# A change to a kernel

A Trainium2 kernel in raw Bass. Each change is traced through the code before it is run; then its result is given, and at the end why.

## The inputs

From the reference program:

~~~python
kernel_name = 'mk_xattn_ffn_d2_seqx_r8_1f17cd'
~~~

The reference program's inputs, by name, type and shape:

~~~text
x: float32 [8, 128, 512]
ctx_4096: float32 [8, 128, 512]
mask_1x1xSxS2_ff0: float32 [1, 1, 128, 128]
L0_xattn_Wq: float32 [512, 512]
L0_xattn_bq: float32 [512]
L0_xattn_Wk: float32 [512, 512]
L0_xattn_bk: float32 [512]
L0_ffn_W: float32 [512, 512]
L0_ffn_b: float32 [512]
L0_ffn_A: float32 [64, 512]
L0_ffn_B: float32 [512, 64]
L0_ffn_gate_w: float32 [4, 512]
L0_ffn_gate_b: float32 [4]
L1_xattn_q_proj_w: float32 [4096, 512]
L1_xattn_k_proj_w: float32 [1024, 512]
L1_xattn_v_proj_w: float32 [1024, 512]
L1_xattn_o_proj_w: float32 [512, 4096]
L1_xattn_q_norm_w: float32 [128]
L1_xattn_k_norm_w: float32 [128]
L1_ffn_gate_w: int32 [512, 1792]
L1_ffn_gate_z: int32 [4, 1792]
L1_ffn_gate_s: float32 [4, 1792]
L1_ffn_up_w: int32 [512, 1792]
L1_ffn_up_z: int32 [4, 1792]
L1_ffn_up_s: float32 [4, 1792]
L1_ffn_down_w: int32 [1792, 512]
L1_ffn_down_z: int32 [14, 512]
L1_ffn_down_s: float32 [14, 512]
~~~

## The kernel

This version passes the check below. Parts that the changes do not touch are left out, as marked.

~~~python
from contextlib import ExitStack
import concourse.bass as bass
from concourse import mybir
F32 = mybir.dt.float32
F32R = mybir.dt.float32r
I32 = mybir.dt.int32
ALU = mybir.AluOpType
ACT = mybir.ActivationFunctionType
AX_X = mybir.AxisListType.X
P = 128
T = 8
HALF = T // 2
D = 512
KT = D // P
TOK = T * P
NKV = 8
REP = 4
RANKS = (8, 16, 32, 64)
RMAX = RANKS[-1]
NR = len(RANKS)
# ... lines 21 to 35 left out
BODY = 2 * T
DRAIN = STEPS - 7
TURNED = STEPS - 3
def cross_attention_ffn(nc, x, ctx, ctxT, wk0, wq0, bqk, wkey, wffn, wval, agT, bTb, gate_b, norm_w, mask,
                        wqo, ffn_w, ffn_z, ffn_s, out):
    with ExitStack() as stack:
        def sb(name, shape, dt=F32):
            return stack.enter_context(nc.sbuf_tensor(name, shape, dt))
        def sem(name):
            return stack.enter_context(nc.semaphore(name))
        resid = sb("resid", [P, T, D])
        xnT_hi = sb("xnT_hi", [P, KT, TOK], F32R)
        xnT_lo = sb("xnT_lo", [P, KT, TOK], F32R)
        split = sb("split", [P, 4, 2 * KT * D], F32R)
        kv = sb("kv", [P, 2 * T * KT * 2 * P])
# ... lines 51 to 55 left out
        probT_hi = sb("probT_hi", [P, D], F32R)
        probT_lo = sb("probT_lo", [P, D], F32R)
        aoT_hi = sb("aoT_hi", [P, D], F32R)
        aoT_lo = sb("aoT_lo", [P, D], F32R)
        vcur_hi = sb("vcur_hi", [P, P], F32R)
        vcur_lo = sb("vcur_lo", [P, P], F32R)
        ident = sb("ident", [P, P])
# ... lines 63 to 69 left out
        gb = sb("gb", [P, NR])
        gds = sb("gds", [P, UNITS, 3 * KT])
        gu_s = sb("gu_s", [P, 2, 2 * KT])
        down_s = sb("down_s", [P, 2, KT])
        st = sb("st", [P, T, 6])
        mv = sb("mv", [P, T, 2])
        veps = sb("veps", [P, T])
        rstd = sb("rstd", [P, T])
        ssq = sb("ssq", [P, 2, REP])
        msq = sb("msq", [P, 2, REP])
        rms = sb("rms", [P, 4, REP])
        nmax = sb("nmax", [P, T])
        rsum = sb("rsum", [P, T])
        rinv = sb("rinv", [P, T])
        sc = sb("sc", [P, T, NR])
        pmax = sb("pmax", [P, T, NR])
        ind = sb("ind", [P, T, NR - 1])
        scr = nc.dram_tensor("block_bounce", (2, KT, 32, KT, 2 * P), F32, kind="Internal").ap()
        key_scr = nc.dram_tensor("key_bounce", (4, KT, 32, KT, P), F32, kind="Internal").ap()
        norm = tb[:].rearrange("p (a n) -> p a n", a=2)
        score, sq = land[:, 0, 0:D], land[:, 0, D:2 * D]
        def raw_slot(i):
            return raw[:, i, :] if i < 2 else land[:, 1, (i - 2) * D:(i - 1) * D]
        QUART = KT * TOK
        q0T = kv[:, 0:QUART].rearrange("p (m n) -> p m n", m=KT)
        k0T = kv[:, QUART:2 * QUART].rearrange("p (m n) -> p m n", m=KT)
# ... lines 96 to 106 stand in the diff
        def key_columns(pr, e, t):
            cols = kv[:, bass.ds(pr * 2 * TOK + t * 2 * P, 2 * P)]
            return cols.rearrange("p (b c) -> p b c", b=KT)[:, :, e * 32:(e + 1) * 32]
        val = kv[:, 2 * QUART:4 * QUART]
        UW = 3 * D
        GATE, UP, DOWN = (slice(k * D, (k + 1) * D) for k in range(3))
        def unit_raw(par, which):
            a = (2 * par + which) * UW
            return kv[:, a:a + UW]
        def gated(par):
            a = 4 * UW + par * TOK
            return kv[:, a:a + TOK]
        accT = kv[:, 2 * QUART:3 * QUART].rearrange("p (c n) -> p c n", c=KT)
        upped, tmp_a, tmp_b, tmp_c = (kv[:, 3 * QUART + k * TOK:3 * QUART + (k + 1) * TOK] for k in range(4))
        hidden = tb[:]
        def unit_w(par, part):
            return split[:, 1 - par, part * D:(part + 1) * D]
        def unit_h(par, part):
            a = (2 * par + part) * TOK
            return split[:, 2:4, :].rearrange("p b n -> p (b n)")[:, a:a + TOK]
        def wbuf(b, part):
            return split[:, b, part * KT * D:(part + 1) * KT * D].rearrange("p (m n) -> p m n", m=KT)
        def ctxT_half(h, part):
# ... lines 130 to 135 left out
        DENSE_BANK = (0, 1, 2, 3, 6, 7, 0, 1)
# ... lines 137 to 139 left out
        def attended(i, part):
            if i > DRAIN and i % 2 == 0:
                return spare(part * D, D)
            return (aoT_hi, aoT_lo)[part][:]
        def probs(i, part):
            if i > DRAIN + 2 and i % 2 == 0:
                return spare((2 + part) * D, D)
            return (probT_hi, probT_lo)[part][:]
# ... lines 148 to 176 left out
        def chunk_raw(c):
            if c < FIRST:
                return kv[:, 3 * QUART + c * D:3 * QUART + (c + 1) * D]
            return raw_slot(c % RING)
        p0T = (headT, prob)
        def as32(ap):
            return ap.bitcast(F32)
        def heads(ap):
            return ap.rearrange("p (h n) -> p h n", h=REP)
        def over(col, n):
            return col.unsqueeze(2).to_broadcast([P, col.shape[1], n])
        def tile(t):
            return slice(t * P, (t + 1) * P)
        def ln_buf(k, t):
            if k == 0:
                return (headT[:], score, prob[:], sq)[t % HALF]
            return kv[:, 2 * QUART + t * D:2 * QUART + (t + 1) * D] if k == 3 else (headT, score)[t % 2][:]
# ... lines 194 to 213 left out
        bank = [pair[i // 2][:, i % 2 * D:(i % 2 + 1) * D] for i in range(8)]
# ... lines 215 to 219 left out
        s_lora = sem("lora_loaded")
# ... lines 221 to 233 left out
        s_xt = sem("ln_transposed")
        s_xhi = sem("ln_hi")
        s_xlo = sem("ln_lo")
        s_kq = sem("kq0_product")
        s_kqe = sem("kq0_copied")
        s_sc0 = sem("scores0")
        s_mx0 = sem("max0")
        s_nm0 = sem("negmax0")
        s_ex0 = sem("exp0")
        s_ri0 = sem("rinv0")
        s_pt0 = sem("probs0_transposed")
        s_pe0 = sem("probs0_copied")
        s_pv0 = sem("pv0")
        s_at0 = sem("attended0")
        s_ka = sem("key_product")
        s_ks = sem("key_squares")
        s_km = sem("key_meansq")
        s_kr = sem("key_rms")
        s_kn = sem("key_normed")
        s_kt = sem("key_blocks_turned")
        s_kw = [sem("key_blocks_written0"), sem("key_blocks_written1")]
        s_kl = [sem("key_landed0"), sem("key_landed1")]
# ... lines 256 to 263 stand in the diff
        s_ve1 = sem("value_copied")
        s_a = sem("q_product")
        s_sq = sem("q_squares")
        s_ms = sem("q_meansq")
        s_rr = sem("q_rms")
        s_tq = sem("q_blocks_turned")
        s_tp = sem("prob_blocks_turned")
        s_qt = sem("q_copied")
        s_bw = sem("blocks_written")
        s_br = sem("blocks_landed")
        s_c = sem("scores")
        s_sm = sem("masked")
        s_mx = sem("negmax")
        s_ex = sem("exp")
        s_ri = sem("rinv")
        s_pn = sem("probs_normed")
        s_pt = sem("probs_hi")
        s_ptl = sem("probs_lo")
        s_vh = sem("step_values_hi")
        s_vl = sem("step_values_lo")
        s_e = sem("pv")
        s_ah = sem("attended_hi")
        s_al = sem("attended_lo")
# ... lines 287 to 374 left out
        def half(h):
            return slice(h * D, (h + 1) * D)
# ... lines 377 to 387 left out
        def _(sp):
            def load(c, src):
                if c >= FIRST + RING:
                    lo_done(sp, c - RING)
                sp.dma_start(chunk_raw(c), src).then_inc(s_first[c] if c < FIRST else s_raw[c % RING], 16)
            for k in range(KT):
                load(3 * k, wk0[k])
                for h in range(2):
                    load(3 * k + 1 + h, ctxT[k, :, h * D:(h + 1) * D])
            for h in range(2):
                tiles = slice(HALF * h, HALF * (h + 1))
                sp.dma_start(resid[:, tiles, :], x[tiles].rearrange("b p d -> p b d")).then_inc(s_x[h], 16)
                if h == 0:
                    for dst, src in ((bias, bqk), (nw, norm_w), (mask_sb, mask), (gb, gate_b.to_broadcast([P, NR])),
                                     (gds, ffn_s)):
                        sp.dma_start(dst[:], src).then_inc(s_small, 16)
            def weights(first, end):
                for c in range(first, end):
                    w, c0 = [(w, c0) for w, c0 in ((wq0, WQ0), (wkey, WKEY), (wffn, WFFN), (wval, WVAL))
                             if c >= c0][-1]
                    load(c, w[c - c0])
            for c in range(WQ0, WFFN):
                weights(c, c + 1)
                if c == WKEY - 1:
                    sp.dma_start(ctxn, ctx.rearrange("b p d -> p b d")).then_inc(s_ctxn, 16)
# ... lines 413 to 419 stand in the diff
                    sp.wait_ge(s_kl[m % 2], 32 * (m // 2 - 1))
                for quad in range(KT):
                    sp.dma_start(key_scr[m % 4][:, :, quad, :].rearrange("d e c -> e d c"),
                                 turned(m)[32 * quad:32 * (quad + 1), :].rearrange("e (d c) -> e d c", d=KT))\
                        .then_inc(s_kw[m % 2], 16)
            def key_read(m):
                sp.wait_ge(s_kw[m % 2], 16 * KT * (m // 2 + 1))
                for e in range(2):
                    sp.dma_start(key_tile(m, e), key_scr[m % 4].rearrange("d e b c -> (d e) b c")[:, :, e * 64:(e + 1) * 64])\
                        .then_inc(s_kl[m % 2], 16)
            key_write(0)
            key_write(1)
            key_read(0)
            for m in range(3, 2 * T + 2):
                if m <= 2 * T:
                    key_write(m - 1)
                key_read(m - 2)
                if 4 <= m < 4 + KT:
                    weights(WFFN + m - 4, WFFN + m - 3)
                if T + 4 <= m < T + 4 + KT:
                    weights(WVAL + m - T - 4, WVAL + m - T - 3)
            weights(WVAL + KT, WGRP)
            for k in range(KT):
                load(WGRP + k, wqo[k])
            def group_chunk(n):
                lo_done(sp, WGRP + n - (2 if n >= KT + 2 else KT))
                sp.dma_start(raw[:, n % 2, :], wqo[n]).then_inc(s_wq[n % 2], 16)
            def bounce_columns(c):
                return slice(0 if c < STEPS else P, 2 * P if c >= PLAG else P)
            def bounce_write(c):
                cols = bounce_columns(c)
                if c < STEPS:
                    sp.wait_ge(s_tq, c + 1)
                if c >= PLAG:
                    sp.wait_ge(s_tp, c - PLAG + 1)
                if c >= 2:
                    sp.wait_ge(s_br, 16 * (c - 1))
                for quad in range(KT):
                    rows = slice(32 * quad, 32 * (quad + 1))
                    sp.dma_start(scr[c % 2][:, :, quad, cols].rearrange("d e c -> e d c"),
                                 tb[rows, :].rearrange("e (d c) -> e d c", d=KT)[:, :, cols]).then_inc(s_bw, 16)
            def bounce_read(c):
                cols = bounce_columns(c)
                sp.wait_ge(s_bw, 16 * KT * (c + 1))
                if c >= 2:
                    sp.wait_ge(s_qt, min(c - 1, STEPS))
                if c >= PLAG + 2:
                    sp.wait_ge(s_ptl, c - PLAG - 1)
                sp.dma_start(land[:, c % 2, :].rearrange("p (b c) -> p b c", b=KT)[:, :, cols],
                             scr[c % 2].rearrange("d e b c -> (d e) b c")[:, :, cols]).then_inc(s_br, 16)
# ... lines 470 to 483 left out
            def load_part(i, par, which):
                src = (ffn_w[i], ffn_z[bass.ds(i, 1), :].to_broadcast([P, UW]))[which]
                sp.dma_start(unit_raw(par, which).bitcast(I32), src).then_inc(s_uw[par], 16)
            for j in range(-LEAD, STEPS - 2):
                step(j)
                if j in FIRST_UNITS:
                    par, which = FIRST_UNITS[j]
                    sp.wait_ge(s_c, BODY * -(-(par + 1) * 2 * UW // (2 * TOK)))
                    load_part(par, par, which)
            with sp.Fori(0, UNITS // 2 - 1) as p:
                for u in range(2):
                    sp.wait_ge(s_uu, 2 * p + u + 1)
                    sp.wait_ge(s_ud, 2 * p + u + 1)
                    for which in range(2):
                        load_part(2 * p + u + 2, u, which)
            for t in range(T):
                by_pool = sum(k <= t for k in OUT_POOL)
                if t in OUT_POOL:
                    sp.wait_ge(s_po, by_pool)
                else:
                    sp.wait_ge(s_add, DONE + t + 1 - by_pool)
                sp.dma_start(out[t], resid[:, t, :]).then_inc(s_out, 16)
            sp.wait_ge(s_out, 16 * T)
        @block.gpsimd
        def _(pool):
            pool.memset(ident[:], 0.0).then_inc(s_const, 1)
# ... lines 510 to 513 left out
            pool.affine_select(out=ident[:], in_=ident[:], compare_op=ALU.not_equal, fill=1.0, base=0,
                               pattern=[[-1, P]], channel_multiplier=1).then_inc(s_const, 1)
            pool.wait_ge(s_const, 5)
            def lo(c, n=None):
                pool.wait_ge(s_hi, (c if n is None else n) + 1)
                pool.tensor_tensor(chunk_dst(c, 1), chunk_raw(c), as32(chunk_dst(c, 0)),
                                   ALU.subtract).then_inc(s_lo, 1)
            def ln_rstd(k, h):
                n = 2 * k + h
                first, end = LN_GROUPS[h] if k == 3 else (HALF * h, HALF * (h + 1))
                cols, size = slice(first, end), end - first
                pool.wait_ge(s_ag, T * k + end)
                pool.tensor_tensor(veps[:, cols], mv[:, cols, 1], eps[:, 0:size], ALU.add).then_inc(s_ve, 1)
                pool.wait_ge(s_ve, n + 1)
                pool.tensor_tensor(rstd[:, cols], veps[:, cols], mhalf[:, 0:size], ALU.pow).then_inc(s_rstd, 1)
            def rms_of(par, n, s_in, s_mid, s_done):
                pool.wait_ge(s_in, n)
                pool.tensor_tensor(msq[:, par, :], ssq[:, par, :], eps[:, 0:REP], ALU.add).then_inc(s_mid, 1)
                pool.wait_ge(s_mid, n)
                pool.tensor_tensor(rms[:, (n - 1) % 4, :], msq[:, par, :], mhalf[:, 0:REP], ALU.pow).then_inc(s_done, 1)
            for k in range(KT):
                lo(3 * k)
            ln_rstd(0, 0)
            for c in range(WQ0, WQ0 + 2):
                lo(c)
            ln_rstd(0, 1)
            for c in range(WQ0 + 2, WFFN):
                lo(c)
            for m in range(2 * T):
# ... lines 543 to 548 stand in the diff
                lo(c)
            for h in range(2):
                ln_rstd(2, h)
            for c in range(WGRP, WGRP + KT):
                lo(c)
            def sub(i, p, cols, done):
                n, par = unit_at(p, i), i % 2
                turn = n // 2 if p is None else p + i // 2
                zero = unit_raw(par, 1)[:, cols].bitcast(I32)
                pool.wait_ge(s_uw[par], 32 * (turn + 1))
                pool.tensor_tensor(zero, unit_raw(par, 0)[:, cols].bitcast(I32), zero, ALU.subtract).then_inc(done, 1)
            def sub_gate(i, p):
                sub(i, p, GATE, s_sg)
            def sub_up(i, p):
                sub(i, p, UP, s_su)
            def sub_down(i, p):
                sub(i, p, DOWN, s_sd)
            def hidden_lo(i, p):
                n, par = unit_at(p, i), i % 2
                pool.wait_ge(s_hh, n + 1)
                pool.tensor_tensor(unit_h(par, 1), hidden, as32(unit_h(par, 0)), ALU.subtract).then_inc(s_hl, 1)
            def add_down(i, p, c):
                n = unit_at(p, i)
# ... lines 572 to 589 left out
            def weight_lo(n, p):
                pool.wait_ge(s_wh, at(p, n) - KT + 1)
                pool.tensor_tensor(chunk_dst(WGRP + n, 1), raw[:, n % 2, :], as32(chunk_dst(WGRP + n, 0)),
                                   ALU.subtract).then_inc(s_lo, 1)
            def step(j, p):
                def valid(k):
                    return 0 <= k and (p is not None or k < STEPS)
                if valid(j + 3):
                    i = j + 3
                    pool.wait_ge(s_ri, at(p, i) + 1)
                    pool.tensor_tensor(heads(prob[:]), heads(prob[:]), over(rinv[:, 0:REP], P), ALU.mult)\
# ... lines 601 to 614 left out
                if valid(j + 2):
# ... lines 616 to 618 left out
                    pool.tensor_tensor(vcur_lo[:], val[:, bass.ds(g * P + (i % T) * NKV * P, P)], as32(vcur_hi[:]),
                                       ALU.subtract).then_inc(s_vl, 1)
                if valid(j + 2):
                    i = j + 2
                    pool.wait_ge(s_pt, at(p, i) + 1)
                    pool.tensor_tensor(by_head(probT_lo[:]), landed(i + PLAG, 1), as32(by_head(probT_hi[:])),
                                       ALU.subtract).then_inc(s_ptl, 1)
# ... lines 626 to 633 left out
            def probs_normed(i):
                pool.wait_ge(s_ri, i + 1)
                pool.tensor_tensor(heads(prob[:]), heads(prob[:]), over(rinv[:, 0:REP], P), ALU.mult).then_inc(s_pn, 1)
            def values_lo(i):
                pool.wait_ge(s_vh, i + 1)
                pool.tensor_tensor(step_values(i, 1), value_tile(i), as32(step_values(i, 0)),
                                   ALU.subtract).then_inc(s_vl, 1)
# ... lines 641 to 650 left out
            pool.tensor_tensor(by_head(probs(STEPS - 4, 1)), landed(STEPS - 4 + PLAG, 1),
                               as32(by_head(probs(STEPS - 4, 0))), ALU.subtract).then_inc(s_ptl, 1)
# ... lines 653 to 682 left out
        def _(act):
            def hi(c):
# ... lines 685 to 689 left out
                act.activation(chunk_dst(c, 0), chunk_raw(c), ACT.Copy).then_inc(s_hi, 1)
            def ln_hi(k, t, keep=False):
                n = T * k + t
                act.wait_ge(s_xt, n + 1)
                src = ln_bank(k, t)[:].rearrange("p (m n) -> p m n", m=KT)
                if keep:
                    act.activation(xnT32[:, :, tile(t)], src, ACT.Copy)
                act.activation(xnT_hi[:, :, tile(t)], src, ACT.Copy).then_inc(s_xhi, 1)
# ... lines 698 to 709 left out
                for t in {6: range(HALF), 8: (4, 5), 9: (6, 7)}.get(n, ()):
                    ln_hi(0, t)
                if 2 * KT <= n < 3 * KT:
                    hi(WKEY + n - 2 * KT)
            for c in range(WKEY + KT, WFFN):
                hi(c)
            p0 = norm[:].rearrange("p a n -> p (a n)")
            for b in range(T):
                act.wait_ge(s_nm0, b // HALF + 1)
                act.activation(p0[:, tile(b)], bank[4 + b // HALF][:, tile(b % HALF)], ACT.Exp,
                               bias=nmax[:, b:b + 1], scale=SCALE0, accum_out=rsum[:, b:b + 1]).then_inc(s_ex0, 1)
            for h in range(2):
                act.wait_ge(s_pt0, HALF * (h + 1))
                act.activation(p0T[h][:], bank[h][:], ACT.Copy).then_inc(s_pe0, 1)
            def squares(src, par, s_done):
                for h in range(REP):
                    done = act.activation(sq[:, tile(h)], src[:, tile(h)], ACT.Square, scale=float(P) ** -0.5,
                                          accum_out=ssq[:, par, h:h + 1])
                done.then_inc(s_done, 1)
            for m in range(2 * T):
                act.wait_ge(s_ka, m + 1)
                if m >= 2:
                    act.wait_ge(s_kr, m - 1)
# ... lines 733 to 738 stand in the diff
                    hi(WFFN + m - (T + 1))
            for c in range(WVAL, WVAL + KT):
                if c == WVAL:
                    act.wait_ge(s_ka, 2 * T)
# ... lines 743 to 749 stand in the diff
            def copy_values(m):
                act.wait_ge(s_v, m + 1)
                vb, t = divmod(m, T)
                act.activation(val[:, t * NKV * P + vb * D:t * NKV * P + (vb + 1) * D], bank[6 + m % 2][:],
                               ACT.Copy).then_inc(s_ve1, 1)
            for m in range(T + 3):
                copy_values(m)
                if 3 <= m:
                    ln_hi(2, m - 3)
                for c in ((WGRP, WGRP + 1, WGRP + 2), (WGRP + 3,))[m - T + 1] if T - 1 <= m <= T else ():
                    hi(c)
            def weight_hi(n, p):
                turn = (n - KT) // 2 + 1 if p is None else BODY // 2 * p + (n - KT) // 2 + 1
                k = n % (2 * KT)
                act.wait_ge(s_wq[n % 2], 16 * turn)
                if n in (KT, 2 * KT) and p is None:
                    act.wait_ge(s_v, T + HALF if n == KT else 2 * T)
                if k == 0 and (p is not None or n >= 4 * KT):
                    act.wait_ge(s_a, at(p, n) - T)
                if k == KT and (p is not None or n >= 4 * KT):
                    act.wait_ge(s_f, at(p, n) - KT - T)
                act.activation(chunk_dst(WGRP + n, 0), raw[:, n % 2, :], ACT.Copy).then_inc(s_wh, 1)
            def step(j, p):
                def valid(k):
                    return 0 <= k and (p is not None or k < STEPS)
                if valid(j):
# ... lines 776 to 778 left out
                    act.activation(aoT_hi[:], bank[6][:], ACT.Copy).then_inc(s_ah, 1)
# ... lines 780 to 796 left out
                if valid(j + LEAD - 1):
# ... lines 798 to 803 left out
                    act.activation(by_head(headT[:]), landed(i, 0), ACT.Copy, scale=wqk[:, 0:1]).then_inc(s_qt, 1)
                if valid(j + 2):
# ... lines 806 to 809 left out
                    act.activation(vcur_hi[:], val[:, bass.ds(g * P + (i % T) * NKV * P, P)], ACT.Copy)\
                        .then_inc(s_vh, 1)
                if valid(j + 2):
# ... lines 813 to 816 left out
                    act.activation(by_head(probT_hi[:]), landed(i + PLAG, 1), ACT.Copy).then_inc(s_pt, 1)
# ... lines 818 to 826 left out
            def ready(i, p, cols, part, done):
                act.activation(unit_w(i % 2, part), unit_raw(i % 2, 1)[:, cols].bitcast(I32), ACT.Copy).then_inc(done, 1)
# ... lines 829 to 851 left out
            def attended_hi(i):
# ... lines 853 to 855 left out
                act.activation(attended(i, 0), attend_bank(i), ACT.Copy).then_inc(s_ah, 1)
# ... lines 857 to 864 left out
            def query_heads(i):
                act.wait_ge(s_br, 16 * (i + 1))
                act.wait_ge(s_c, i)
                act.activation(by_head(headT[:]), landed(i, 0), ACT.Copy, scale=wqk[:, 0:1]).then_inc(s_qt, 1)
            def values_hi(i):
                if i != TURNED - 1:
                    act.wait_ge(s_e, i if i < TURNED else i - 1)
                act.activation(step_values(i, 0), value_tile(i), ACT.Copy).then_inc(s_vh, 1)
            def probs_hi(i):
                if i < TURNED:
                    act.wait_ge(s_br, 16 * (i + PLAG + 1))
                    act.activation(by_head(probs(i, 0)), landed(i + PLAG, 1), ACT.Copy).then_inc(s_pt, 1)
                else:
                    act.wait_ge(s_pp, i - TURNED + 1)
                    act.activation(probs(i, 0), turn_bank(i), ACT.Copy).then_inc(s_pt, 1)
# ... lines 880 to 920 left out
            def scales(i, p):
                act.activation(gu_s[:, i % 2, :], gds[:, bass.ds(unit_at(p, i), 1), 0:2 * KT], ACT.Copy)\
                    .then_inc(s_gs, 1)
            def down_scales(i, p):
                act.activation(down_s[:, i % 2, :], gds[:, bass.ds(unit_at(p, i), 1), 2 * KT:3 * KT], ACT.Copy)\
                    .then_inc(s_ds, 1)
            def first(h, which):
                src, dst, tmp = ((0, 1), gated(0), tmp_a) if which == 0 else ((7, 4) if h == 0 else (0, 4), upped, tmp_b)
                if which == 0 and h == 1:
                    src = (1, 2)
                for k in range(2):
                    act.wait_ge(s_it, 2 * KT * h + KT * which + k + 1)
                    act.activation((dst, tmp)[k][:, half(h)], bank[src[k]][:], ACT.Copy,
                                   scale=gu_s[:, 0, KT * which + k:KT * which + k + 1]).then_inc(s_ta, 1)
            def silu(i, p, cols=slice(0, TOK)):
                act.activation(gated(i % 2)[:, cols], gated(i % 2)[:, cols], ACT.Silu).then_inc(s_si, 1)
            def take(i, p, pos, dst, scale):
                act.wait_ge(s_it, item(unit_at(p, i), pos))
                act.activation(dst, pair[pair_of(i, p, pos)][:], ACT.Copy, scale=scale).then_inc(s_ta, 1)
            def hidden_hi(i, p):
                n, par = unit_at(p, i), i % 2
                act.wait_ge(s_hm, n + 2)
                act.activation(unit_h(par, 0), hidden, ACT.Copy).then_inc(s_hh, 1)
# ... lines 944 to 993 left out
            def last_hi(h):
                act.wait_ge(s_hm, UNITS + 1 + h)
                act.activation(unit_h(LAST % 2, 0)[:, half(h)], last_sum_bank(h), ACT.Copy).then_inc(s_hh, 1)
# ... lines 997 to 1002 left out
            act.activation(tmp_b, pair[pair_of(LAST, None, 13)][:], ACT.Copy, scale=down_s[:, 1 - LAST % 2, 3:4]).then_inc(s_ta, 1)
            act.wait_ge(s_ds, UNITS)
            for e, (h, c) in enumerate(((0, 0), (0, 3))):
# ... lines 1006 to 1010 left out
                act.activation((tmp_a if c == 0 else tmp_c)[:, half(h)], bank[last_bank(c, h)][:], ACT.Copy,
                               scale=down_s[:, LAST % 2, c:c + 1]).then_inc(s_ta, 1)
            for e, t in enumerate(OUT_POOL):
                act.wait_ge(s_ot, t + 1)
                act.activation(out_tmp(e), bank[out_bank(t)][:], ACT.Copy).then_inc(s_oc, 1)
        @block.vector
        def _(dve):
# ... lines 1018 to 1028 left out
            def ln_norm(k, t):
# ... lines 1030 to 1036 left out
                dve.tensor_scalar(ln_buf(k, t), resid[:, t, :], mv[:, t, 0:1], rstd[:, t:t + 1],
                                  ALU.subtract, ALU.mult).then_inc(s_xn, 1)
            def ln_lo(k, t):
                n = T * k + t
                dve.wait_ge(s_xhi, n + 1)
                dve.tensor_tensor(xnT_lo[:, :, tile(t)], ln_bank(k, t)[:].rearrange("p (m n) -> p m n", m=KT),
                                  as32(xnT_hi[:, :, tile(t)]), ALU.subtract).then_inc(s_xlo, 1)
            def ctx_lo(c):
                dve.wait_ge(s_hi, c + 1)
                dve.tensor_tensor(chunk_dst(c, 1), chunk_raw(c), as32(chunk_dst(c, 0)), ALU.subtract)\
# ... lines 1047 to 1059 left out
            dve.tensor_tensor(wqk[:], nw[:, 0:1], nw[:, 1:2], ALU.mult).then_inc(s_wqk, 1)
# ... lines 1061 to 1067 left out
            for h in range(2):
                cols = slice(HALF * h, HALF * (h + 1))
                dve.wait_ge(s_sc0, HALF * (h + 1))
                dve.tensor_reduce(rinv[:, cols], heads(bank[4 + h][:]), AX_X, ALU.max).then_inc(s_mx0, 1)
                dve.wait_ge(s_mx0, h + 1)
                dve.tensor_scalar(nmax[:, cols], rinv[:, cols], -SCALE0, None, ALU.mult).then_inc(s_nm0, 1)
            dve.wait_ge(s_nm0, 2)
            for h in range(2):
                cols = slice(HALF * h, HALF * (h + 1))
                dve.wait_ge(s_ex0, HALF * (h + 1))
                dve.reciprocal(rinv[:, cols], rsum[:, cols]).then_inc(s_ri0, 1)
            def key_norm(n):
                dve.wait_ge(s_kr, n + 1)
                cur = heads(bank[KEY_BANK[n % 4]][:])
                dve.tensor_tensor(cur, cur, over(rms[:, n % 4, :], P), ALU.mult).then_inc(s_kn, 1)
# ... lines 1083 to 1087 left out
                    dve.wait_ge(s_kw[(n - 3) % 2], 16 * KT * ((n - 3) // 2 + 1))
                dve.transpose(by_block(turned(n)), split32(bank[KEY_BANK[n % 4]][:])).then_inc(s_kt, 1)
            for b in range(T):
                if b % HALF == 0:
                    key_norm(b // HALF)
                if b % HALF == 2:
                    key_turn(b // HALF)
                dve.wait_ge(s_ri0, b // HALF + 1)
                dve.wait_ge(s_pv0, b + 1)
                dve.scalar_tensor_tensor(out=resid[:, b, :], in0=bank[PV_BANK[b % 4]][:], scalar=rinv[:, b:b + 1],
                                         in1=resid[:, b, :], op0=ALU.mult, op1=ALU.add).then_inc(s_at0, 1)
            for m in range(2, 2 * T + 1):
                if m == 2:
                    dve.wait_ge(s_at0, T)
                    ln_stats(1, 0)
                if m >= 3:
                    key_norm(m - 1)
                if 4 <= m < 4 + T:
                    ln_norm(1, m - 4)
                if m >= 3:
                    key_turn(m - 1)
                if m == 3:
                    ln_tile_stats(HALF)
                    ln_tile_stats(HALF + 1)
# ... lines 1112 to 1125 stand in the diff
            dve.tensor_copy(pmax[:, :, 0], sc[:, :, 0]).then_inc(s_rt, 1)
            for r in range(1, NR):
                dve.wait_ge(s_rt, 2 + r)
                dve.tensor_tensor(pmax[:, :, r], pmax[:, :, r - 1], sc[:, :, r], ALU.max).then_inc(s_rt, 1)
            dve.wait_ge(s_rt, 2 + NR)
            dve.tensor_tensor(ind[:], pmax[:, :, 0:NR - 1],
                              pmax[:, :, NR - 1:NR].to_broadcast([P, T, NR - 1]), ALU.is_lt).then_inc(s_rt, 1)
# ... lines 1133 to 1141 stand in the diff
                if t % HALF == HALF - 1:
                    dve.wait_ge(s_add, t + 1)
                    ln_stats(2, t // HALF)
            for t in range(T + 1):
                if t < T:
                    ln_norm(2, t)
                if t >= 1:
                    ln_lo(2, t - 1)
            def add_out(j, p):
                dve.wait_ge(s_f, at(p, j) + 1)
                dve.tensor_tensor(resid[:, j % T, :], bank[7][:], resid[:, j % T, :], ALU.add).then_inc(s_add, 1)
            def early_lo(n):
                dve.wait_ge(s_wh, n - KT + 1)
                dve.tensor_tensor(chunk_dst(WGRP + n, 1), raw[:, n % 2, :], as32(chunk_dst(WGRP + n, 0)),
                                  ALU.subtract).then_inc(s_elo, 1)
            def step(j, p):
                def valid(k):
                    return 0 <= k and (p is not None or k < STEPS)
                if valid(j + 3):
                    dve.wait_ge(s_ex, at(p, j + 3) + 1)
                    if p is not None or j + 3 >= 1:
                        dve.wait_ge(s_pn, at(p, j + 3))
                    dve.reciprocal(rinv[:, 0:REP], rsum[:, 0:REP]).then_inc(s_ri, 1)
                if valid(j - 1):
                    add_out(j - 1, p)
                if valid(j):
                    dve.wait_ge(s_ah, at(p, j) + 1)
                    dve.tensor_tensor(aoT_lo[:], bank[6][:], as32(aoT_hi[:]), ALU.subtract).then_inc(s_al, 1)
# ... lines 1170 to 1180 left out
                if valid(j + 4):
# ... lines 1182 to 1185 left out
                    for h in range(REP):
                        cur = bank[2 + i % 2][:, tile(h)]
                        done = dve.scalar_tensor_tensor(out=cur, in0=cur, scalar=rms[:, i % 4, h:h + 1],
                                                        in1=mask_sb[:], op0=ALU.mult, op1=ALU.add)
# ... lines 1190 to 1212 left out
            def attended_lo(i):
                dve.wait_ge(s_ah, i + 1)
                dve.tensor_tensor(attended(i, 1), attend_bank(i), as32(attended(i, 0)), ALU.subtract).then_inc(s_al, 1)
            def masked_max(i):
                dve.wait_ge(s_c, i + 1)
                dve.wait_ge(s_rr, i + 1)
                for h in range(REP):
                    cur = bank[2 + i % 2][:, tile(h)]
                    done = dve.scalar_tensor_tensor(out=cur, in0=cur, scalar=rms[:, i % 4, h:h + 1],
                                                    in1=mask_sb[:], op0=ALU.mult, op1=ALU.add)
# ... lines 1223 to 1226 left out
            def late_probs_lo(i):
                dve.wait_ge(s_pt, i + 1)
                dve.tensor_tensor(probs(i, 1), turn_bank(i), as32(probs(i, 0)), ALU.subtract).then_inc(s_plo, 1)
# ... lines 1230 to 1268 left out
            def take(i, p, pos, dst, scale, acc, in_place=False):
                cur = pair[pair_of(i, p, pos)][:]
                dve.wait_ge(s_it, item(unit_at(p, i), pos))
                done = dve.scalar_tensor_tensor(out=cur if in_place else dst, in0=cur, scalar=scale, in1=acc,
                                                op0=ALU.mult, op1=ALU.add)
                done.then_inc(s_u3 if in_place else s_tv, 1)
            def take_down(i, p, pos, c, first):
# ... lines 1276 to 1279 left out
                if first:
                    dve.wait_ge(s_it, item(n, pos))
                    dve.tensor_scalar(accT[:, c, :], pair[pair_of(i, p, pos)][:], scale, None, ALU.mult).then_inc(s_tv, 1)
                else:
                    take(i, p, pos, accT[:, c, :], scale, accT[:, c, :])
            def times_silu(i, cols, src, done):
                dve.tensor_tensor(hidden[:, cols], src, gated(i % 2)[:, cols], ALU.mult).then_inc(s_hm, 1)
            def unit(i, p):
# ... lines 1288 to 1314 left out
                times_silu(i, slice(0, TOK), pair[pair_of(i, p, SUM)][:], None)
            def first_take(h, k, src, dst, in_place=False):
                which = 0 if dst is not upped else 1
                dve.wait_ge(s_it, 2 * KT * h + KT * which + k + 1)
                cur = bank[src][:]
                done = dve.scalar_tensor_tensor(out=cur if in_place else dst[:, half(h)], in0=cur,
                                                scalar=gu_s[:, 0, KT * which + k:KT * which + k + 1],
                                                in1=dst[:, half(h)], op0=ALU.mult, op1=ALU.add)
# ... lines 1323 to 1349 left out
            def last_sum(h):
# ... lines 1351 to 1354 left out
                dve.scalar_tensor_tensor(out=cur, in0=cur, scalar=gu_s[:, LAST % 2, 2 * KT - 1:2 * KT],
                                         in1=upped[:, half(h)], op0=ALU.mult, op1=ALU.add).then_inc(s_u3, 1)
                dve.wait_ge(s_u3, UNITS + 1 + h)
                dve.wait_ge(s_si, UNITS + 1)
                dve.tensor_tensor(cur, cur, gated(LAST % 2)[:, half(h)], ALU.mult).then_inc(s_hm, 1)
            def last_lo(h):
                dve.wait_ge(s_hh, UNITS + h)
                dve.tensor_tensor(unit_h(LAST % 2, 1)[:, half(h)], last_sum_bank(h),
                                  as32(unit_h(LAST % 2, 0)[:, half(h)]), ALU.subtract).then_inc(s_hl, 1)
# ... lines 1364 to 1368 left out
            dve.scalar_tensor_tensor(out=accT[:, 2, :], in0=pair[pair_of(LAST, None, 12)][:], scalar=down_s[:, 1 - LAST % 2, 2:3],
                                     in1=accT[:, 2, :], op0=ALU.mult, op1=ALU.add).then_inc(s_tv, 1)
            dve.wait_ge(s_ds, UNITS)
            for h, c in ((0, 1), (0, 2), (1, 0), (1, 1), (1, 2), (1, 3)):
# ... lines 1373 to 1381 left out
                dve.scalar_tensor_tensor(out=dst, in0=bank[last_bank(c, h)][:], scalar=down_s[:, LAST % 2, c:c + 1],
                                         in1=dst, op0=ALU.mult, op1=ALU.add).then_inc(s_tv, 1)
# ... lines 1384 to 1389 left out
        def _(pe):
# ... lines 1391 to 1394 left out
            def ln_transpose(k, t):
# ... lines 1396 to 1410 left out
                for m in range(KT):
                    done = pe.transpose(ln_bank(k, t)[:, tile(m)], ln_buf(k, t)[:, tile(m)], ident[:])
                done.then_inc(s_xt, 1)
            pe.wait_ge(s_const, 5)
            for _ in range(10):
                pe.matmul(bank[7][:, tile(0)], ident[:], ident[:], start=True, stop=True)
            def kq0(n, k):
                m, h = kq_item(n)
                is_q = n // (2 * KT)
                r_hi, r_lo = (ctxT_half(h, 0)[:, k, :], ctxT_half(h, 1)[:, k, :]) if not is_q else \
                    (xnT_hi[:, k, h * D:(h + 1) * D], xnT_lo[:, k, h * D:(h + 1) * D])
# ... lines 1422 to 1462 left out
            for b in range(T):
                pe.wait_ge(s_ex0, b + 1)
                pe.transpose(bank[b // HALF][:, tile(b % HALF)], p0[:, tile(b)], ident[:]).then_inc(s_pt0, 1)
            keys(1)
            pe.wait_ge(s_ctxn, 16)
            for b in range(T):
                pe.wait_ge(s_pe0, b // HALF + 1)
                if b == 3:
                    pe.wait_ge(s_pe0, 2)
                if b >= 4:
                    pe.wait_ge(s_at0, b - 3)
                pe.matmul(bank[PV_BANK[b % 4]][:], p0T[b // HALF][:, tile(b % HALF)], ctxn[:, b, :],
                          start=True, stop=True).then_inc(s_pv0, 1)
            def dense(t):
                for k in range(KT):
                    three(bank[DENSE_BANK[t]][:], xnT_hi[:, k, tile(t)], xnT_lo[:, k, tile(t)],
                          wbuf(0, 0)[:, k, :], wbuf(0, 1)[:, k, :], k == 0, False)
            for m in range(2, 2 * T):
                keys(m)
                if 6 <= m < 6 + T:
                    ln_transpose(1, m - 6)
            lo_done(pe, WVAL - 1)
            pe.wait_ge(s_at0, T)
# ... lines 1486 to 1492 stand in the diff
                for k in range(KT):
                    c = (t % HALF) * (RMAX + NR)
                    done = pe.matmul(bank[6 + t // HALF][:, c:c + RMAX + NR], xnT32[:, k, tile(t)], ag_sb[:, k, :],
# ... lines 1496 to 1515 stand in the diff
                pe.wait_ge(s_add, t - HALF - 1)
                dense(t)
                routed(t)
            def values(m):
                vb, t = divmod(m, T)
                if t == 0:
                    lo_done(pe, WVAL + KT * (vb + 1) - 1)
                if m >= 2:
                    pe.wait_ge(s_ve1, m - 1)
                else:
                    pe.wait_ge(s_add, HALF + m + 1)
                for k in range(KT):
                    done = three(bank[6 + m % 2][:], ctxT_tile(t, 0, k), ctxT_tile(t, 1, k),
                                 wbuf(1 - vb, 0)[:, k, :], wbuf(1 - vb, 1)[:, k, :], k == 0, k == KT - 1)
                done.then_inc(s_v, 1)
            for m in range(T + 3):
                values(m)
                if 2 <= m < T + 2:
                    ln_transpose(2, m - 2)
            pe.wait_ge(s_add, T)
            def product(dst, w, r_hi, r_lo):
                pe.matmul(dst, w, r_hi, start=True, stop=False)
                return pe.matmul(dst, w, r_lo, start=False, stop=True)
            def first(h, which, k, b):
                product(bank[b][:], unit_w(0, which)[:, tile(k)], xnT_hi[:, k, half(h)], xnT_lo[:, k, half(h)])\
                    .then_inc(s_it, 1)
            def both(i, p, q, kind, k):
                par = i % 2
                for h in range(2):
                    if kind in "GU":
                        w, r_hi, r_lo = unit_w(par, 0 if kind == "G" else 1), xnT_hi[:, k, half(h)], xnT_lo[:, k, half(h)]
# ... lines 1547 to 1583 left out
            def step(j, p):
# ... lines 1585 to 1588 left out
                if valid(j + LEAD):
# ... lines 1590 to 1601 left out
                    for k in range(KT):
                        done = three(bank[i % 2][:], xnT_hi[:, k, tile(t)], xnT_lo[:, k, tile(t)],
# ... lines 1604 to 1607 left out
                if valid(j + 4):
# ... lines 1609 to 1614 left out
                    cols = key_columns(pr, i // T % 2, t)
# ... lines 1616 to 1618 left out
                    for h in range(REP):
                        done = pe.matmul(bank[2 + i % 2][:, tile(h)], headT[:, tile(h)], cols, start=True, stop=True)
                    done.then_inc(s_c, 1)
                def attend():
# ... lines 1623 to 1630 left out
                    three(bank[6][:], vcur_hi[:], vcur_lo[:], probT_hi[:], probT_lo[:], True, True)\
# ... lines 1632 to 1634 left out
                if valid(j):
# ... lines 1636 to 1643 left out
                    for h in range(REP):
                        done = three(bank[7][:], aoT_hi[:, tile(h)], aoT_lo[:, tile(h)],
# ... lines 1646 to 1649 left out
            def scores(i):
                pe.wait_ge(s_qt, i + 1)
                pe.wait_ge(s_ex, i - 1)
                cols = key_columns(i // BODY, i // T % 2, i % T)
                for h in range(REP):
                    done = pe.matmul(bank[2 + i % 2][:, tile(h)], headT[:, tile(h)], cols, start=True, stop=True)
                done.then_inc(s_c, 1)
            def probs_transpose(i):
# ... lines 1658 to 1660 left out
                for h in range(REP):
                    done = pe.transpose(turn_bank(i)[:, tile(h)], prob[:, tile(h)], ident[:])
# ... lines 1663 to 1757 left out
            for t in range(T):
# ... lines 1759 to 1763 left out
                for c in range(KT):
                    done = pe.transpose(bank[out_bank(t)][:, tile(c)], accT[:, c, tile(t)], ident[:])
# ... lines 1766 to 1770 left out
def kernel(**inputs):
# ... lines 1772 to 1775 left out
    def rows(w):
# ... lines 1777 to 1783 left out
    laid = {
        "x": a["x"],
        "ctx": a["ctx_4096"],
        "ctxT": a["ctx_4096"].reshape(TOK, D).T.reshape(KT, P, TOK),
        "wk0": rows(a["L0_xattn_Wk"]).reshape(KT, P, D),
        "wq0": rows(a["L0_xattn_Wq"]).reshape(KT, P, D),
        "bqk": np.concatenate([a["L0_xattn_bq"].reshape(KT, P).T, a["L0_xattn_bk"].reshape(KT, P).T], 1),
        "wkey": blocks(rows(a["L1_xattn_k_proj_w"]), D).reshape(2 * KT, P, D),
        "wffn": rows(a["L0_ffn_W"]).reshape(KT, P, D),
        "wval": blocks(rows(a["L1_xattn_v_proj_w"]), D).reshape(2 * KT, P, D),
        "agT": rows(np.concatenate([a["L0_ffn_A"], a["L0_ffn_gate_w"]], 0))
            .reshape(KT, P, RMAX + NR).transpose(1, 0, 2),
        "bTb": np.concatenate([rows(a["L0_ffn_B"]), a["L0_ffn_b"][None]], 0),
# ... lines 1797 to 1799 left out
        "wqo": np.concatenate([blocks(rows(a["L1_xattn_q_proj_w"]), D),
                               rows(a["L1_xattn_o_proj_w"]).reshape(NKV, REP, P, D)], 1).reshape(-1, P, D),
# ... lines 1802 to 1814 left out
~~~

## The check

Each version is built for the chip and then run in the instruction-level simulator with its race detector on. The run must end, and the outputs must be finite and agree with the reference within bounds. A version can fail by a data race, a semaphore race, a deadlock, NaN or inf, wrong values, a read of memory that it has not written, or a refusal by the build. The simulator fills memory that was never written with NaN and refuses most reads of bytes that still belong to an earlier tile. The race detector takes semaphore waits and drains, with what follows from them, as order. Queue order serves between TensorE's matmuls and transposes, except in the row-tile case below; on another engine it does not order a compute instruction's write after an earlier compute instruction's read, whatever the distance. It also counts as data races, when nothing orders them, two engines on one PSUM bank and 32-partition quadrant, reads included; two matmuls from different row tiles of one tiling mode into one bank and quadrant; and two Pool instructions in which different Q7 cores both read or both write the same 16 partitions, the cores being counted from each operand's start partition. A wait on an engine's compute instruction covers its earlier compute instructions. Most reads of SBUF or PSUM bytes last written under another tensor's name are refused, padding included.

## Change 1, to the kernel above

~~~diff
--- before.py
+++ after.py
@@ -96,11 +96,18 @@
         ctxn = kv[:, 2 * QUART:3 * QUART].rearrange("p (b n) -> p b n", b=T)
         xnT32 = kv[:, 3 * QUART:4 * QUART].rearrange("p (m n) -> p m n", m=KT)
         o = 2 * QUART
-        hs = kv[:, o:o + T * RMAX].rearrange("p (b n) -> p b n", b=T)
-        hmT = kv[0:RMAX + 1, o + T * RMAX:o + T * RMAX + TOK]
-        o += T * RMAX + TOK
-        btb_sb = kv[0:RMAX + 1, o:o + D]
-        ag_sb = kv[:, o + D:o + D + KT * (RMAX + NR)].rearrange("p (m n) -> p m n", m=KT)
+        hs_rows = kv[:, o:o + T * 2 * RMAX].rearrange("p (b n) -> p b n", b=T)
+        hs = kv[:, o:o + T * 2 * RMAX].rearrange("p (b s n) -> p b s n", b=T, s=2)
+        o += T * 2 * RMAX
+        b_raw, bias_raw = kv[:, o:o + D], kv[:, o + D:o + 2 * D]
+        o += 2 * D
+        ag_sb = kv[:, o:o + KT * (RMAX + NR)].rearrange("p (m n) -> p m n", m=KT)
+        b_twice, b_low = aoT_hi, aoT_lo
+        hm_split = (probT_hi, probT_lo)
+        LOWS = slice(RMAX, P)
+        def hm_ones(h):
+            return xnT_hi[:, h, 0:D]
+        BIAS_LO = slice(RMAX + 32, P)
         def key_tile(m, e):
             pairs = kv[:, 0:2 * QUART].rearrange("p (g t b c) -> p g t b c", g=NKV // 2, t=T, b=KT)
             return pairs[:, m // T * 2 + e, m % T]
@@ -256,8 +263,13 @@
         s_h = sem("lora_down_product")
         s_rt = sem("routing_chain")
         s_ht = sem("lora_transposed")
-        s_one = sem("ones_row")
-        s_he = sem("lora_copied")
+        s_one = sem("bias_rows_const")
+        s_bh = sem("lora_up_hi")
+        s_bl = sem("lora_up_lo")
+        s_bb = sem("bias_lo")
+        s_he = sem("lora_hi")
+        s_hc = sem("lora_hi_copied")
+        s_hlo = sem("lora_lo")
         s_w = sem("ffn0_product")
         s_add = sem("resid_added")
         s_v = sem("value_product")
@@ -413,7 +425,9 @@
                 if c == WFFN - 1:
                     sp.wait_ge(s_pv0, T)
                     sp.dma_start(ag_sb, agT).then_inc(s_lora, 16)
-                    sp.dma_start(btb_sb, bTb).then_inc(s_lora, 16)
+                    for half_rows in (slice(0, RMAX), LOWS):
+                        sp.dma_start(b_raw[half_rows, :], bTb[0:RMAX, :]).then_inc(s_lora, 16)
+                    sp.dma_start(bias_raw[LOWS, :], bTb[RMAX:RMAX + 1, :].to_broadcast([P - RMAX, D])).then_inc(s_lora, 16)
             def key_write(m):
                 sp.wait_ge(s_kt, m + 1)
                 if m >= 4:
@@ -543,6 +557,10 @@
                 rms_of(m % 2, m + 1, s_ks, s_km, s_kr)
                 if m in (1, 3):
                     ln_rstd(1, m // 2)
+                if m == 5:
+                    pool.wait_ge(s_bh, 1)
+                    pool.tensor_tensor(b_low[0:RMAX, :], b_raw[0:RMAX, :], as32(b_twice[0:RMAX, :]), ALU.subtract)\
+                        .then_inc(s_bl, 1)
                 if T + 1 <= m < T + 1 + KT:
                     lo(WFFN + m - (T + 1))
             for c in range(WVAL, WVAL + 2 * KT):
@@ -733,6 +751,11 @@
                 if m >= 1:
                     act.wait_ge(s_ks, m)
                 squares(bank[KEY_BANK[m % 4]], m % 2, s_ks)
+                if m == 4:
+                    act.wait_ge(s_lora, 64)
+                    act.activation(b_twice[:], b_raw, ACT.Copy).then_inc(s_bh, 1)
+                if m == 5:
+                    act.activation(b_low[LOWS, :], bias_raw[LOWS, :], ACT.Copy).then_inc(s_bh, 1)
                 if 7 <= m < 7 + T:
                     ln_hi(1, m - 7, keep=True)
                 if T + 1 <= m < T + 1 + KT:
@@ -743,7 +766,9 @@
                 hi(c)
             for h in range(2):
                 act.wait_ge(s_ht, HALF * (h + 1))
-                act.activation(hmT[0:RMAX, h * D:(h + 1) * D], bank[4 + h][0:RMAX, :], ACT.Copy).then_inc(s_he, 1)
+                act.activation(hm_split[h][:], bank[4 + h][:], ACT.Copy).then_inc(s_he, 1)
+            for h in range(2):
+                act.activation(hm_ones(h)[0:RMAX, :], bank[4 + h][0:RMAX, :], ACT.Copy).then_inc(s_hc, 1)
             act.wait_ge(s_w, T)
             for c in range(WVAL + KT, WGRP):
                 hi(c)
@@ -1112,14 +1137,16 @@
                 if m == 4:
                     ln_stats(1, 1, done=2)
                 if m == 6:
-                    dve.memset(hmT[RMAX:RMAX + 1, :], 1.0).then_inc(s_one, 1)
+                    dve.wait_ge(s_bh, 2)
+                    dve.tensor_tensor(b_low[BIAS_LO, :], bias_raw[BIAS_LO, :], as32(b_low[BIAS_LO, :]), ALU.subtract)\
+                        .then_inc(s_bb, 1)
                 if 7 <= m < 7 + T:
                     ln_lo(1, m - 7)
             for h in range(2):
                 cols = slice(HALF * h, HALF * (h + 1))
                 src = bank[6 + h][:, 0:HALF * (RMAX + NR)].rearrange("p (b n) -> p b n", b=HALF)
                 dve.wait_ge(s_h, HALF * (h + 1))
-                dve.tensor_copy(hs[:, cols, :], src[:, :, 0:RMAX])
+                dve.tensor_copy(hs[:, cols, :, :], src[:, :, 0:RMAX].unsqueeze(2).to_broadcast([P, HALF, 2, RMAX]))
                 dve.tensor_tensor(sc[:, cols, :], src[:, :, RMAX:RMAX + NR],
                                   gb[:].unsqueeze(1).to_broadcast([P, HALF, NR]), ALU.add).then_inc(s_rt, 1)
             dve.wait_ge(s_rt, 2)
@@ -1133,9 +1160,15 @@
             dve.wait_ge(s_rt, 3 + NR)
             for r in range(1, NR):
                 rows = slice(RANKS[r - 1], RANKS[r])
-                dve.tensor_tensor(hs[:, :, rows], hs[:, :, rows],
-                                  ind[:, :, r - 1:r].to_broadcast([P, T, RANKS[r] - RANKS[r - 1]]), ALU.mult)\
+                dve.tensor_tensor(hs[:, :, :, rows], hs[:, :, :, rows],
+                                  ind[:, :, r - 1:r].unsqueeze(2).to_broadcast([P, T, 2, RANKS[r] - RANKS[r - 1]]), ALU.mult)\
                     .then_inc(s_rt, 1)
+            dve.wait_ge(s_ht, 1)
+            dve.memset(as32(xnT_hi[LOWS, 0:2, 0:D]), 1.0 / 32).then_inc(s_one, 1)
+            for h in range(2):
+                dve.wait_ge(s_he, h + 1)
+                dve.tensor_tensor(hm_split[h][LOWS, :], bank[4 + h][LOWS, :], as32(hm_split[h][LOWS, :]), ALU.subtract)\
+                    .then_inc(s_hlo, 1)
             for t in range(T):
                 dve.wait_ge(s_w, t + 1)
                 dve.tensor_tensor(resid[:, t, :], bank[DENSE_BANK[t]][:], resid[:, t, :], ALU.add).then_inc(s_add, 1)
@@ -1486,7 +1519,7 @@
             for t in range(2):
                 pe.wait_ge(s_xlo, T + HALF + t + 1)
                 dense(t)
-            pe.wait_ge(s_lora, 32)
+            pe.wait_ge(s_lora, 64)
             pe.wait_ge(s_kt, 2 * T - 2)
             pe.wait_ge(s_xlo, 2 * T)
             for t in range(T):
@@ -1496,20 +1529,25 @@
                                      start=(k == 0), stop=(k == KT - 1))
                 done.then_inc(s_h, 1)
             def routed(t):
-                pe.matmul(bank[DENSE_BANK[t]][:], hmT[:, tile(t)], btb_sb, start=False, stop=True).then_inc(s_w, 1)
+                pe.matmul(bank[DENSE_BANK[t]][:], hm_split[t // HALF][:, tile(t % HALF)], b_twice[:], start=False, stop=False)
+                pe.matmul(bank[DENSE_BANK[t]][:], hm_ones(t // HALF)[:, tile(t % HALF)], b_low[:], start=False, stop=True).then_inc(s_w, 1)
             for t in range(2, HALF):
                 dense(t)
             pe.wait_ge(s_rt, 3 + NR + NR - 1)
             pe.wait_ge(s_kt, 2 * T)
             for t in range(T):
-                pe.transpose(bank[4 + t // HALF][0:RMAX, tile(t % HALF)], hs[:, t, :], ident[:]).then_inc(s_ht, 1)
+                pe.transpose(bank[4 + t // HALF][:, tile(t % HALF)], hs_rows[:, t, :], ident[:]).then_inc(s_ht, 1)
             for t in range(HALF, HALF + 2):
                 dense(t)
-            pe.wait_ge(s_he, 1)
+            pe.wait_ge(s_hlo, 1)
+            pe.wait_ge(s_hc, 1)
+            pe.wait_ge(s_bl, 1)
+            pe.wait_ge(s_bb, 1)
             pe.wait_ge(s_one, 1)
             for t in range(HALF):
                 routed(t)
-            pe.wait_ge(s_he, 2)
+            pe.wait_ge(s_hlo, 2)
+            pe.wait_ge(s_hc, 2)
             for t in range(HALF, HALF + 2):
                 routed(t)
             for t in range(HALF + 2, T):
~~~

### Trace

1. The diff, in order.
 - Views: `hs` becomes [P,8,2,64] with flat view `hs_rows`. `b_raw`, `bias_raw` and `ag_sb` follow it in `kv` from 2*QUART. `b_twice`/`b_low` alias `aoT_hi`/`aoT_lo`; `hm_split` aliases `probT_hi`/`probT_lo`; `hm_ones(h)` is `xnT_hi[:, h, 0:512]`.
 - Semaphores: `s_bh`, `s_bl`, `s_bb`, `s_hc`, `s_hlo` added; `s_one`, `s_he` kept.
 - SP: four DMAs on `s_lora`, total 64.
 - Pool m=5: low part of B. ACT m=4 and m=5: `b_twice`, then bias high part. DVE m=6: bias low part.
 - ACT: full copies of banks 4 and 5, then `hm_ones` rows 0..63.
 - DVE: doubled copy and 4-D masks, memset of 1/32, low parts of hm.
 - PE: `s_lora` 64, 128-row transposes, two matmuls in `routed`, new waits.

2. Space inside `kv`. Offsets from 2*QUART: hs 0..1023, b_raw 1024..1535, bias_raw 1536..2047, ag 2048..2319. QUART is 4096, so xnT32 at 4096 is untouched and `key_tile` stays below 2*QUART. The earlier tenant is `ctxn`, read by the PV matmuls; `sp.wait_ge(s_pv0, T)` precedes all four DMAs. DVE writes hs far later, after waiting for `s_pv0` up to 8.

3. Are all bytes of `b_raw` written before ACT reads 128 rows? Rows 0..63 and `LOWS` 64..127 each get `bTb[0:64]`, and `bias_raw[LOWS]` gets row 64 broadcast to 64. Including ag, that is 4*16 = 64, and ACT waits for the full total, as the Trainium skill asks of DMA completion. No intermediate count is relied upon.

4. Can ACT's wait at m=4 block the DMA it waits for? SP needs 8 PV matmuls. PE issues them after `keys(1)` and before `keys(2)`, and ACT at m=4 has already passed `s_ka` 5. No cycle. Pool at m=5 needs `s_bh` 1, done by ACT in m=4. DVE at m=6 needs `s_bh` 2, done in ACT m=5, which itself needs only keys and rms of earlier index.

5. Constant tiles. `b_twice` is B_hi in both halves. Pool writes `b_low[0:64]` = B - B_hi; its `b_raw` read is ordered by `s_bh` after ACT's `s_lora` wait. ACT writes `b_low[64:128]` = bias_hi; DVE replaces rows 96..127 in place by bias - bias_hi after `s_bh` 2. Pool and ACT touch disjoint rows. Start partitions are 0, 64 and 96, and both SBUF inputs of the DVE subtract start at 96, so the warning about inputs in different quadrants does not apply. Only ACT increments `s_bh`, so neither wait can be met by a foreign increment.

6. Doubled hs. `src[:, :, 0:64]` unsqueezed is [P,4,1,64], broadcast to [P,4,2,64], matching `hs[:, cols, :, :]`. The mask is `ind` [P,8,1] unsqueezed to [P,8,1,1], broadcast to [P,8,2,8/16/32]. These have three free dimensions, and the skill names the tensor_tensor form as three 3-D patterns; read as dimensions within the partition, they fit. Increments of `s_rt` are unchanged: 2, then 1+3, then 1, then 3, giving 10 = 3+NR+NR-1. PE's wait matches, and covers the copies too.

7. Transposes. `hs_rows[:, t, :]` is 128 wide, so row s*64+n of bank 4 or 5 holds hm[n] twice. Rows 64..127 are newly written. Earlier users of these banks, where they are key or LN banks, are behind `s_kt` 16 and `s_xlo` 16 on PE. Their exact map is left out.

8. PSUM overlap between ACT and DVE. ACT reads bank 4 whole (`s_he` 1), bank 5 whole (`s_he` 2), then bank 4 rows 0..63, then bank 5 rows 0..63. DVE reads bank 4 rows 64..127 after `s_he` 1. Can these meet? DVE on bank 4 may run with ACT on bank 5, or with ACT on bank 4 quadrants 0 and 1 against DVE's 2 and 3. The skill states that different quadrants of one bank do not collide. For bank 5, `s_he` 2 closes the full read first. The DVE in-place write to `hm_split[h][LOWS]` also follows ACT's write by the same wait.

9. Overwriting `xnT_hi`. The target is k = 0,1, tokens 0..511, which dense(0..3) read. PE order is dense(0), dense(1), logits, dense(2), dense(3), then transposes. `dve.wait_ge(s_ht, 1)` therefore covers all four. dense(4..7) read tokens 512 and up. What about DVE's own earlier reads in `ln_lo(1, t)`, which DVE queue order does not protect? They increment `s_xlo`; PE waits for 16 before the transposes, and DVE waits on `s_ht`, so the chain closes. ACT's `hm_ones` rows 0..63 come after `s_ht` 4 or 8, and rows 64..127 belong to the memset.

10. PE reads. For t=0..3: `s_hlo` 1 implies `s_he` 1; `s_hc` 1 gives rows 0..63; `s_one` gives the 1/32 rows for both h; `s_bl` implies `b_twice`; `s_bb` implies `s_bh` 2. For t=4,5: `s_hlo` 2 and `s_hc` 2. t=6,7 follow, with `s_add` 1 and 2. DVE reaches the `s_add` loop only after `s_hlo` 2, which needs `s_he` 2 and eight transposes, all before PE's `s_hlo` waits. No deadlock.

11. Arithmetic. First matmul: (hm_hi + hm_lo)*B_hi. Second: hm_hi*B_lo + 32*(1/32)*bias_hi + 32*(1/32)*bias_lo. Only hm_lo*B_lo is dropped, as in a three-product split. The group runs from dense's start=True to stop=True on the last matmul, in one bank and all quadrants. Every operand is F32R with K=128. The memset writes through an F32 view; 1/32 is a power of two, so rounding changes nothing. Whether the builder wants an F32R producer there, the Trainium skill does not say.

12. Later reuse. `copy_values(1)` overwrites b_raw and `copy_values(0)` hs; they follow `s_v`, which PE issues after `s_add`, hence after `routed`, hence after `s_bl` and `s_bb`. ACT's later writes of `probT_hi`, `aoT_hi` and `xnT_hi` follow `act.wait_ge(s_w, T)`. DVE has waited for `s_w` 8 before writing `aoT_lo`. Pool's `probT_lo` follows `s_pt` from ACT. Uses of aoT and probT before m=4, if any, are in left-out lines.

13. Weighing. No printed line leaves a fault. The riskiest new access is the memset over `xnT_hi` while the dense phase runs; `dve.wait_ge(s_ht, 1)` behind dense(3) closes it. Remaining doubt is the builder's view of the F32 memset feeding an F32R matmul. The forecast is a pass.

Verdict before the run: it passes the check (chance of passing: 79 in 100).

### Result

The version passed the check. It also gave the right result on a Trainium2 chip.

## Why change 1 passed

A near version failed with a data race:

~~~text
RaceCondition: Serialization hazard (Pool instruction with Q7 core 6 reading SBUF partitions 96-111 then Pool instruction with Q7 core 0 reading SBUF partitions 96-111): the earlier instruction is Pool instruction #49 and engine Pool is only synchronized with Pool instructions through #48 when the current instruction issues; two Q7 cores both reading, or both writing, the same 16 SBUF partitions at the same time can corrupt data and hang the Pool engine (seen on trn2 hardware). Make the Pool engine wait for the earlier instruction's completion before it issues the current one.
Earlier instruction:
[cut]
~~~

From that version to this one:

~~~diff
--- before.py
+++ after.py
@@ -267,4 +267,5 @@
         s_bh = sem("lora_up_hi")
         s_bl = sem("lora_up_lo")
+        s_bb = sem("bias_lo")
         s_he = sem("lora_hi")
         s_hc = sem("lora_hi_copied")
@@ -560,8 +561,4 @@
                     pool.wait_ge(s_bh, 1)
                     pool.tensor_tensor(b_low[0:RMAX, :], b_raw[0:RMAX, :], as32(b_twice[0:RMAX, :]), ALU.subtract)\
-                        .then_inc(s_bl, 1)
-                if m == 6:
-                    pool.wait_ge(s_bh, 2)
-                    pool.tensor_tensor(b_low[BIAS_LO, :], bias_raw[BIAS_LO, :], as32(b_low[BIAS_LO, :]), ALU.subtract)\
                         .then_inc(s_bl, 1)
                 if T + 1 <= m < T + 1 + KT:
@@ -1140,4 +1137,8 @@
                 if m == 4:
                     ln_stats(1, 1, done=2)
+                if m == 6:
+                    dve.wait_ge(s_bh, 2)
+                    dve.tensor_tensor(b_low[BIAS_LO, :], bias_raw[BIAS_LO, :], as32(b_low[BIAS_LO, :]), ALU.subtract)\
+                        .then_inc(s_bb, 1)
                 if 7 <= m < 7 + T:
                     ln_lo(1, m - 7)
@@ -1541,5 +1542,6 @@
             pe.wait_ge(s_hlo, 1)
             pe.wait_ge(s_hc, 1)
-            pe.wait_ge(s_bl, 2)
+            pe.wait_ge(s_bl, 1)
+            pe.wait_ge(s_bb, 1)
             pe.wait_ge(s_one, 1)
             for t in range(HALF):
~~~

The most fragile spot is the low part of the bias rows, partitions 96 to 127. Here it runs on VectorE: `dve.tensor_tensor(b_low[BIAS_LO, :], bias_raw[BIAS_LO, :], as32(b_low[BIAS_LO, :]), ALU.subtract)`, after `dve.wait_ge(s_bh, 2)`.

The near version issued the same subtract from Pool at m == 6. The rule that decides it comes from the task's check and the message: Q7 cores are counted from the operand's start partition, and two cores must not both read the same 16 partitions without a wait between. With start 96, core 0 reads 96-111. Pool instruction #49, whose core 6 reads 96-111, fits a full-height operand starting at 0; it is likely the `rms_of` power of that trip. Pool was synchronized with itself only through #48, and `pool.wait_ge(s_bh, 2)` waits on a ScalarE copy of m == 5 that had not waited for #49, so it does not cover #49.

The Pool subtract that remains, on `b_low[0:RMAX, :]`, starts at 0, so cores 0 to 3 keep the partitions they have in the full-height neighbours. With the work on two engines, PE waits `s_bl` 1 and `s_bb` 1 separately.

The trace in hindsight. The forecast was right, but the main risk went untested. Step 5 placed the bias subtract on DVE and checked starts 0, 64 and 96 for row overlap and DVE quadrants; no step counted Q7 cores for the new Pool subtract, which is safe because it starts at 0.

One sentence of step 9 is wrong in a detail: "ACT's `hm_ones` rows 0..63 come after `s_ht` 4 or 8". Both copies stand in a second loop, after the first has waited for 4 and then 8, so both follow 8. The conclusion of the step stands.

The recounts of `s_lora` 64, `s_rt` 10 and the `kv` offsets hold. The pass settles the doubt in step 11 about the F32 memset feeding an F32R matmul. Steps 7 and 12 rest partly on left-out lines.

To carry over. When a change adds a Pool compute instruction on a partition slice that does not start at 0, count the Q7 cores from each operand's start and look for a Pool self-wait between it and neighbouring Pool instructions on those partitions. A wait on another engine's semaphore need not cover the preceding Pool instruction.
